# A change to a kernel

A Trainium2 kernel in Tile for eight cores. Each change is traced through the code before it is run; then its result is given, and at the end why.

## The inputs

From the reference program:

~~~python
kernel_name = 'mk_adaln_attn_ffn_d1_seqx_r8_5ad9c4'
~~~

The reference program's inputs, by name, type and shape, before any split over the cores:

~~~text
x: bfloat16 [128, 32, 256]
cond_2048: bfloat16 [128, 256]
L0_cond_rms_weight: bfloat16 [256]
L0_cond_Wk: bfloat16 [256, 256]
L0_cond_Wo: bfloat16 [256, 256]
L0_cond_ln_gamma: bfloat16 [256]
L0_cond_ln_beta: bfloat16 [256]
L0_attn_W_attn: bfloat16 [256, 768]
L0_attn_b_attn: bfloat16 [768]
L0_attn_W_proj: bfloat16 [256, 256]
L0_attn_b_proj: bfloat16 [256]
L0_cond2_W_ih: bfloat16 [256, 768]
L0_cond2_W_hh: bfloat16 [256, 768]
L0_cond2_b_ih: bfloat16 [768]
L0_cond2_b_hh: bfloat16 [768]
L0_ffn_weight: bfloat16 [256, 256]
L0_ffn_scale_weight: bfloat16 [256]
L0_ffn_bias: bfloat16 [256]
~~~

## The kernel

This version passes the check below.

~~~python
import numpy as np
import ml_dtypes
from concourse import bass, mybir
BF = mybir.dt.bfloat16
F32 = mybir.dt.float32
AF = mybir.ActivationFunctionType
OP = mybir.AluOpType
AX = mybir.AxisListType
ROUNDS = [(0, 16), (16, 16)]
CHUNKS = [(0, 8), (8, 8), (16, 8), (24, 4), (28, 1), (29, 2), (31, 1)]
def input_shard_spec():
    return {"x": (("core_a", "core_b", "hbm"), None, None)}
def _pack(d):
    off, arrs, o = {}, [], 0
    for k, a in d.items():
        a = np.asarray(a, dtype=np.float32)
        off[k] = (o, a.shape[1])
        arrs.append(a)
        o += a.shape[1]
    return off, np.concatenate(arrs, axis=1)
def _consts():
    p = np.arange(128)[:, None]
    c = np.arange(512)[None, :]
    c32, c128 = c[:, :32], c[:, :128]
    first = {"BS": (p // 4 == c32), "I128": (p == c128)}
    key, m = p % 32, 2.0 ** (-(8.0 / 32) * 1)
    val = np.where(key <= c32, (key - c32) * m, -30000.0).astype(np.float32)
    hi = val.astype(ml_dtypes.bfloat16).astype(np.float32)
    sel = np.zeros((128, 4))
    sel[0, 0] = sel[0, 2] = sel[1, 2] = sel[0, 3] = 1.0
    sel[1, 1] = sel[1, 3] = 0.5
    second = {
        "TM": (p // 8 == c // 32),
        "I32R": (p % 32 == c128 % 32),
        "I32X": (p % 32 == c // 16),
        "G4": (p // 32 == c128 // 32),
        "ONE32": (p // 32 == c32 // 8),
        "BB": np.where(p < 32, hi, np.where((p < 64) & (key <= c32), val - hi, 0.0)),
        "SEL": sel,
        "FQ": (p // 64 == c32 // 16) & (p % 16 == c32 % 16),
    }
    f = {
        "GM": (p // 8 == c128 // 8),
        "MS": (p % 8 == c[:, :8]),
        "MH": np.where((p // 8) % 4 == c[:, :4], 8.0 ** -0.5, 0.0),
        "MR": (p // 32 == c[:, :4]),
        "MJ": ((p // 16) % 4 == c[:, :4]),
        "EPS": np.full((128, 1), 1e-6),
    }
    (o1, a1), (o2, a2), (o3, a3) = _pack(first), _pack(second), _pack(f)
    return o1, a1.astype(ml_dtypes.bfloat16), o2, a2.astype(ml_dtypes.bfloat16), o3, a3
def kernel(tc, ins, outs):
    nc = tc.nc
    out = outs[0]
    x, cond = ins["x"], ins["cond_2048"]
    o1, a1, o2, a2, o3, a3 = _consts()
    c1_d = nc.inline_tensor(a1, name="c_first")
    c2_d = nc.inline_tensor(a2, name="c_second")
    cf_d = nc.inline_tensor(a3, name="c_f32")
    ET = mybir.EngineType
    with (
        tc.sbuf_pool(name="w", bufs=1) as W,
        tc.sbuf_pool(name="st", bufs=2) as ST,
        tc.psum_pool(name="ps", bufs=1) as PS,
        tc.manual_schedule(engines={ET.PE, ET.Activation, ET.DVE, ET.Pool}),
    ):
        def bank(i, shape=(128, 512), dt=F32):
            return PS.tile(list(shape), dt, tag="b%d" % i, name="b%d" % i)
        def mm(o, l, r, start, stop=True, tp=None):
            nc.tensor.matmul(o, l, r, start=start, stop=stop, skip_group_check=True, tile_position=tp)
        xt = W.tile([128, 4, 256], BF, name="xt")
        c1 = W.tile([128, a1.shape[1]], BF, name="c1")
        c2 = W.tile([128, a2.shape[1]], BF, name="c2")
        cf = W.tile([128, a3.shape[1]], F32, name="cf")
        wk = W.tile([128, 2, 256], BF, name="wk")
        wo = W.tile([128, 2, 256], BF, name="wo")
        watt = W.tile([128, 2, 768], BF, name="watt")
        wproj = W.tile([128, 2, 256], BF, name="wproj")
        wih = W.tile([128, 2, 768], BF, name="wih")
        whh = W.tile([128, 2, 768], BF, name="whh")
        wff = W.tile([128, 2, 256], BF, name="wff")
        wrow = W.tile([2, 128], BF, name="wrow")
        qrow = W.tile([2, 128], BF, name="qrow")
        vrow = W.tile([14, 128], BF, name="vrow")
        brow = W.tile([128, 768], BF, name="brow")
        frow = W.tile([128, 256], BF, name="frow")
        h0r = W.tile([16, 256], BF, name="h0r")
        def wview(n):
            return ins[n].rearrange("(k p) n -> p k n", p=128)
        def rows(n):
            return ins[n].rearrange("(n p) -> n p", p=128)
        def row(n):
            return ins[n].rearrange("(o n) -> o n", o=1)
        zt = W.tile([128, 512], BF, name="zt")
        nc.vector.memset(zt[:], 0.0)
        nc.sync.dma_start(out=xt[:], in_=x.rearrange("(g b) t e -> (b t) g e", g=4))
        nc.scalar.dma_start(out=c1[:], in_=c1_d[:, :])
        nc.sync.dma_start(out=wk[:], in_=wview("L0_cond_Wk"))
        nc.gpsimd.dma_start(out=wrow[:], in_=rows("L0_cond_rms_weight"))
        nc.gpsimd.dma_start(out=qrow[:], in_=cond[1:2, :].rearrange("o (n p) -> (o n) p", p=128))
        nc.sync.dma_start(out=cf[:], in_=cf_d[:, :])
        nc.scalar.preload_act_table_set("natural_log_exp_and_others")
        nc.sync.dma_start(out=wo[:], in_=wview("L0_cond_Wo"))
        nc.sync.dma_start(out=c2[:], in_=c2_d[:, :])
        nc.sync.dma_start(out=watt[:], in_=wview("L0_attn_W_attn"))
        for i, (n, k) in enumerate((("L0_cond_ln_gamma", 2), ("L0_cond_ln_beta", 2), ("L0_attn_b_attn", 6),
                                    ("L0_attn_b_proj", 2), ("L0_ffn_scale_weight", 2))):
            o = (0, 2, 4, 10, 12)[i]
            nc.gpsimd.dma_start(out=vrow[o:o + k, :], in_=rows(n))
        for i in range(4):
            nc.vector.memset(brow[:, i * 192:(i + 1) * 192], 0.0)
        nc.vector.memset(frow[:], 0.0)
        RR = [W.tile([128, 32], F32, name="R%d" % i) for i in range(4)]
        for r in RR:
            nc.vector.memset(r[:], 0.0)
        nc.sync.dma_start(out=wproj[:], in_=wview("L0_attn_W_proj"))
        nc.sync.dma_start(out=wih[:], in_=wview("L0_cond2_W_ih"))
        nc.sync.dma_start(out=whh[:], in_=wview("L0_cond2_W_hh"))
        nc.gpsimd.dma_start(out=wff[:], in_=wview("L0_ffn_weight"))
        nc.sync.dma_start(out=brow[0:1, :], in_=row("L0_cond2_b_ih"))
        nc.sync.dma_start(out=brow[1:2, :], in_=row("L0_cond2_b_hh"))
        nc.sync.dma_start(out=frow[0:1, :], in_=row("L0_ffn_bias"))
        pid = nc.sync.partition_id()
        nc.sync.dma_start(out=h0r[:], in_=cond[bass.ds(pid * 16, 16), :])
        def C(k):
            src, (o, n) = (c1, o1[k]) if k in o1 else (c2, o2[k])
            return src[:, o:o + n]
        def Cf(k):
            o, n = o3[k]
            return cf[:, o:o + n]
        I128 = C("I128")
        wb = bank(3)
        def warm(n, cols=512):
            for _ in range(n):
                mm(wb[:, 0:cols], zt[:, 0:128], zt[:, 0:cols], start=True)
        whq = W.tile([128, 2, 768], BF, name="whq")
        whn = W.tile([128, 2, 768], BF, name="whn")
        wfs = W.tile([128, 2, 256], BF, name="wfs")
        for dst, gate, f in ((whq, 0, 0.25), (whq, 1, 0.5), (whq, 2, 0.125), (whn, 0, -0.5), (whn, 2, -0.25)):
            gs = slice(gate * 256, gate * 256 + 256)
            nc.gpsimd.tensor_scalar(dst[:, :, gs], whh[:, :, gs], f, 1.0, op0=OP.mult, op1=OP.mult)
        warm(99, 32)
        brp = [bank(kk) for kk in range(2)]
        for kk in range(2):
            for g in range(4):
                mm(brp[kk][:, g * 32: g * 32 + 32],
                   xt[:, g, kk * 128:(kk + 1) * 128], C("BS"), start=(g == 0))
        brT = W.tile([128, 2, 128], BF, name="brT")
        nc.vector.tensor_copy(brT[:, 0, :], brp[0][:, 0:128])
        nc.scalar.copy(brT[:, 1, :], brp[1][:, 0:128])
        wkT = W.tile([128, 2, 256], BF, name="wkT")
        woT = W.tile([128, 2, 256], BF, name="woT")
        def transpose_w(src, tags):
            tps = [bank(tag, (128, 1024), BF) for tag in tags]
            for hk in range(2):
                for ok in range(2):
                    nc.tensor.transpose(tps[hk][:, ok * 128: ok * 128 + 128],
                                        src[:, ok, hk * 128:(hk + 1) * 128], I128)
            return tps
        tpw = transpose_w(wk, (7, 6))
        nc.vector.tensor_copy(wkT[:, 0, :], tpw[0][:, 0:256])
        nc.scalar.copy(wkT[:, 1, :], tpw[1][:, 0:256])
        wqr = W.tile([2, 128], BF, name="wqr")
        nc.vector.tensor_mul(wqr[:], wrow[:], qrow[:])
        kp = bank(1)
        for kk in range(2):
            mm(kp[:, 0:256], brT[:, kk, :], wkT[:, kk, :], start=(kk == 0))
        sq = W.tile([128, 256], BF, name="sq")
        ssq = W.tile([128, 1], F32, name="ssq")
        nc.scalar.activation(sq[:], kp[:, 0:256], AF.Square, accum_out=ssq[:])
        wqp = bank(5, (128, 1024), BF)
        nc.tensor.transpose(wqp[:, 0:2], wqr[:], I128[:2, :2])
        wq = W.tile([128, 2], BF, name="wq")
        nc.vector.tensor_copy(wq[:], wqp[:, 0:2])
        vv = bank(5)
        for hk in range(2):
            for ok in range(2):
                mm(vv[:, hk:hk + 1], wk[:, ok, hk * 128:(hk + 1) * 128], wq[:, ok:ok + 1],
                   start=(hk == 0 and ok == 0))
        vvs = W.tile([128, 2], BF, name="vvs")
        nc.vector.tensor_copy(vvs[:], vv[:, 0:2])
        for kk in range(2):
            mm(vv[:, 8:9], brT[:, kk, :], vvs[:, kk:kk + 1], start=False)
        tpo = transpose_w(wo, (4, 0))
        num = W.tile([128, 1], F32, name="num")
        nc.vector.tensor_copy(num[:], vv[:, 8:9])
        lr = W.tile([128, 1], F32, name="lr")
        rr = W.tile([128, 1], F32, name="rr")
        nc.scalar.activation(lr[:], ssq[:], AF.Ln, scale=1.0 / 256, bias=Cf("EPS"))
        nc.scalar.activation(rr[:], lr[:], AF.Exp, scale=-0.5)
        sr = W.tile([128, 8], F32, name="sr")
        nc.vector.tensor_scalar(sr[:], Cf("MS"), rr[:], num[:], op0=OP.mult, op1=OP.mult)
        sc = W.tile([128, 1], F32, name="sc")
        nc.vector.tensor_mul(sc[:], rr[:], num[:])
        nc.scalar.copy(woT[:, 0, :], tpo[0][:, 0:256])
        nc.vector.tensor_copy(woT[:, 1, :], tpo[1][:, 0:256])
        sp = bank(1)
        mm(sp[:, 0:8], Cf("GM"), sr[:], start=True)
        bwp = bank(2)
        for kk in range(2):
            mm(bwp[:, 0:256], brT[:, kk, :], woT[:, kk, :], start=(kk == 0))
        nm = W.tile([128, 1], F32, name="nm")
        nc.vector.tensor_reduce(nm[:], sp[:, 0:8], axis=AX.X, op=OP.max, negate=True)
        ee = W.tile([128, 8], F32, name="ee")
        den = W.tile([128, 1], F32, name="den")
        es = W.tile([128, 1], F32, name="es")
        nc.scalar.activation(ee[:], sp[:, 0:8], AF.Exp, bias=nm[:], accum_out=den[:])
        nc.scalar.activation(es[:], sc[:], AF.Exp, bias=nm[:])
        brWo = W.tile([128, 256], BF, name="brWo")
        nc.vector.tensor_copy(brWo[:], bwp[:, 0:256])
        xp = [bank(4 + g) for g in range(4)]
        for g in range(4):
            mm(xp[g][:, 0:256], I128, xt[:, g, :], start=True)
        rden = W.tile([128, 1], F32, name="rden")
        nc.vector.reciprocal(rden[:], den[:])
        brWoS = W.tile([128, 256], BF, name="brWoS")
        nc.vector.tensor_scalar(brWoS[:], brWo[:], es[:], rden[:], op0=OP.mult, op1=OP.mult)
        TM = C("TM")
        mv = W.tile([128, 4, 2], F32, name="mv")
        bs = W.tile([128, 4, 6], F32, name="bs")
        lv = W.tile([128, 4], F32, name="lv")
        rs = W.tile([128, 4], F32, name="rs")
        nmr = W.tile([128, 4], F32, name="nmr")
        xh = W.tile([128, 4, 256], BF, name="xh")
        for g in range(4):
            mm(xp[g][:, 0:256], TM[:, g * 128:(g + 1) * 128], brWoS[:], start=False)
        vp = bank(2, (128, 1024), BF)
        nc.tensor.transpose(vp[:, 0:14], vrow[:], I128[:14, :14])
        warm(4)
        def rstd(p):
            s = slice(2 * p, 2 * p + 2)
            nc.scalar.activation(lv[:, s], mv[:, s, 1], AF.Ln, bias=Cf("EPS"))
            nc.scalar.activation(rs[:, s], lv[:, s], AF.Exp, scale=-0.5)
        def nmr_dve(g):
            s = slice(g, g + 1)
            nc.vector.scalar_tensor_tensor(nmr[:, s], mv[:, g, 0:1], -1.0, rs[:, s], op0=OP.mult, op1=OP.mult)
        def xh_act(g):
            s = slice(g, g + 1)
            nc.scalar.activation(xh[:, g, :], xp[g][:, 0:256], AF.Identity, bias=nmr[:, s], scale=rs[:, s])
        def xh_dve(g):
            s = slice(g, g + 1)
            nc.vector.tensor_scalar(xh[:, g, :], xp[g][:, 0:256], mv[:, g, 0:1], rs[:, s], op0=OP.subtract, op1=OP.mult)
        tpk = {}
        def xh_tr(g):
            h, o = g // 2, (g % 2) * 128
            for kk in range(2):
                if (h, kk) not in tpk:
                    tpk[h, kk] = bank(2 * h + kk, (128, 1024), BF)
                nc.tensor.transpose(tpk[h, kk][:, o:o + 128], xh[:, g, kk * 128:(kk + 1) * 128], I128)
        x1T = W.tile([128, 2, 512], BF, name="x1T")
        vc = W.tile([128, 14], F32, name="vc")
        gam, bet = vc[:, 0:2], vc[:, 2:4]
        def x1_half(h):
            cs = slice(h * 256, h * 256 + 256)
            nc.scalar.activation(x1T[:, 0, cs], tpk[h, 0][:, 0:256], AF.Identity, bias=bet[:, 0:1], scale=gam[:, 0:1])
            nc.vector.tensor_scalar(x1T[:, 1, cs], tpk[h, 1][:, 0:256], gam[:, 1:2], bet[:, 1:2], op0=OP.mult, op1=OP.add)
        def bst(g):
            nc.vector.bn_stats(bs[:, g, :], xp[g][:, 0:256])
        def bag(g):
            nc.vector.bn_aggr(mv[:, g, :], bs[:, g, :])
        bv = W.tile([128, 2], BF, name="bv")
        bp = W.tile([128, 2], F32, name="bp")
        bst(0)
        bst(1)
        bag(0)
        nc.vector.tensor_copy(vc[:], vp[:, 0:14])
        bag(1)
        rstd(0)
        bst(2)
        bst(3)
        nc.vector.tensor_copy(bv[:], vc[:, 8:10])
        nmr_dve(0)
        bag(2)
        bag(3)
        xh_act(0)
        xh_dve(1)
        misc = bank(2)
        for ok in range(2):
            for ik in range(2):
                mm(misc[:, ok:ok + 1], wproj[:, ik, ok * 128:ok * 128 + 128], bv[:, ik:ik + 1],
                   start=(ok == 0 and ik == 0))
        xh_tr(0)
        xh_tr(1)
        rstd(1)
        nc.vector.tensor_add(bp[:], misc[:, 0:2], vc[:, 10:12])
        nmr_dve(3)
        xh_dve(2)
        xh_act(3)
        x1_half(0)
        xh_tr(2)
        xh_tr(3)
        x1_half(1)
        qT = W.tile([128, 2, 512], BF, name="qT")
        kT = W.tile([128, 2, 512], BF, name="kT")
        kbd = W.tile([128, 2, 16, 4, 32], BF, name="kbd")
        pk0, pq0 = [bank(4), bank(0)], [bank(6), bank(1)]
        pk1, pq1 = bank(5), bank(7)
        def qk_mm(dst, off, h, start):
            cs = slice(h * 256, h * 256 + 256)
            for kk in range(2):
                mm(dst, watt[:, kk, off:off + 128], x1T[:, kk, cs], start=(kk == 0 and start))
        for h in range(2):
            qk_mm(pk0[h][:, 0:256], 256, h, True)
            qk_mm(pq0[h][:, 0:256], 0, h, True)
        for d, o in ((pk1, 384), (pq1, 128)):
            for h in range(2):
                qk_mm(d[:, h * 256:h * 256 + 256], o, h, h == 0)
        h0 = W.tile([128, 2, 16], BF, name="h0")
        h0q = W.tile([128, 2, 16], BF, name="h0q")
        for h in range(2):
            cs = slice(h * 256, h * 256 + 256)
            nc.scalar.activation(kT[:, 0, cs], pk0[h][:, 0:256], AF.Identity, bias=vc[:, 6:7])
            nc.vector.tensor_scalar(qT[:, 0, cs], pq0[h][:, 0:256], vc[:, 4:5], None, op0=OP.add)
        nc.scalar.activation(kT[:, 1, :], pk1[:], AF.Identity, bias=vc[:, 7:8])
        def h0_mm(bk):
            hp = bank(bk, (128, 1024), BF)
            for kk in range(2):
                nc.tensor.transpose(hp[:, kk * 16:kk * 16 + 16], h0r[:, kk * 128:(kk + 1) * 128], I128[:16, :16])
            return hp
        def h0_e(hp):
            v = hp[:, 0:32].rearrange("p (k b) -> p k b", k=2)
            nc.scalar.activation(h0[:], v, AF.Copy, scale=2.0)
            nc.scalar.activation(h0q[:], v, AF.Copy, scale=4.0)
        def kexp(hf, h, eng):
            src = kT[:, hf, :].rearrange("p (b k) -> p b k", k=32)
            if eng == "p":
                nc.gpsimd.tensor_scalar(kbd[:, hf, :, h, :], src, Cf("MH")[:, h:h + 1], 1.0, op0=OP.mult, op1=OP.mult)
            else:
                nc.vector.tensor_scalar(kbd[:, hf, :, h, :], src, Cf("MH")[:, h:h + 1], None, op0=OP.mult)
        qx = [W.tile([128, 32, 4, nq], BF, name="qx%d" % r) for r, (q0, nq) in enumerate(ROUNDS)]
        def qexp(r, hfs=(0, 1), eng="v", js=range(4)):
            q0, nq = ROUNDS[r]
            lo, hi = hfs[0] * 16, hfs[-1] * 16 + 16
            for j in js:
                src = qT[:].rearrange("p f (b q) -> p (f b) q", q=32)[:, lo:hi, q0:q0 + nq]
                if eng == "s":
                    nc.scalar.activation(qx[r][:, lo:hi, j, :], src, AF.Copy, scale=Cf("MR")[:, j:j + 1])
                elif eng == "p":
                    nc.gpsimd.tensor_scalar(qx[r][:, lo:hi, j, :], src, Cf("MR")[:, j:j + 1], 1.0, op0=OP.mult, op1=OP.mult)
                else:
                    nc.vector.tensor_scalar(qx[r][:, lo:hi, j, :], src, Cf("MR")[:, j:j + 1], None, op0=OP.mult)
        for h in range(4):
            kexp(0, h, "v" if h < 3 else "p")
        qexp(0, (0,), "v", (0, 1))
        qexp(0, (0,), "p", (2,))
        qexp(0, (0,), "s", (3,))
        kexp(1, 2, "p")
        kexp(1, 3, "p")
        kexp(1, 0, "v")
        kexp(1, 1, "v")
        vcm = W.tile([128, 1024], BF, name="vcm")
        vbd = W.tile([128, 128, 4, 8], BF, name="vbd")
        def v_proj(g):
            pv = bank(4 + g)
            for bb in range(8):
                b = g * 8 + bb
                for kk in range(2):
                    for r in range(4):
                        wv = watt[:, kk, 512:768].rearrange("p (j h d) -> p j h d", h=4, d=8)[:, :, r, :]
                        mm(pv[32 * r:32 * r + 32, bb * 64:bb * 64 + 64],
                           x1T[:, kk, b * 32:b * 32 + 32], wv, start=(bb == 0 and kk == 0), tp=(0, 32 * r))
            return pv
        def v_evac(g, pv):
            nc.scalar.copy(vcm[:, g * 512:(g + 1) * 512], pv[:])
        def vmask(g, r, eng):
            src = vcm[:, g * 512:(g + 1) * 512].rearrange("p (u d) -> p u d", d=8)
            dst = vbd[:, g * 64:(g + 1) * 64, r, :]
            if eng == "s":
                nc.scalar.activation(dst, src, AF.Copy, scale=Cf("MR")[:, r:r + 1])
            elif eng == "v":
                nc.vector.tensor_scalar(dst, src, Cf("MR")[:, r:r + 1], None, op0=OP.mult)
            else:
                nc.gpsimd.tensor_scalar(dst, src, Cf("MR")[:, r:r + 1], 1.0, op0=OP.mult, op1=OP.mult)
        I32R, I32X = C("I32R"), C("I32X")
        P = [W.tile([128, 32, 4, nq], BF, name="P%d" % r) for r, (q0, nq) in enumerate(ROUNDS)]
        Pf = [p[:].rearrange("p f j q -> p (f j q)") for p in P]
        S, dgs, mxs = {}, {}, {}
        def s_bias(r, i, bk):
            q0, nq = ROUNDS[r]
            S[r, i] = bank(bk)
            mm(S[r, i][:].rearrange("p (f q) -> p f q", q=nq), I32R,
               C("BB")[:, q0:q0 + nq].unsqueeze(1).to_broadcast([128, 512 // nq, nq]), start=True)
        def s_mm(r, i):
            q0, nq = ROUNDS[r]
            n = 4 * nq
            for k in range(512 // n):
                f = i * (512 // n) + k
                mm(S[r, i][:, k * n:(k + 1) * n], kbd[:, f // 16, f % 16, :, :].rearrange("p h k -> p (h k)"),
                   qx[r][:, f, :, :].rearrange("p j q -> p (j q)"), start=False)
        def smax(r, i, part=None):
            if (r, i) not in mxs:
                mxs[r, i] = W.tile([128, 16], BF, name="mx%d%d" % (r, i))
            gs = slice(0, 16) if part is None else slice(part * 8, part * 8 + 8)
            nc.vector.tensor_reduce(mxs[r, i][:, gs], S[r, i][:].rearrange("p (b q) -> p b q", q=32)[:, gs, :],
                                    axis=AX.X, op=OP.max, apply_transpose=True, negate=True)
        def sdg(r, i, eng):
            dg = ST.tile([128, 32, 16], BF, name="dg", bufs=4)
            (nc.gpsimd if eng == "p" else nc.vector).tensor_tensor(
                dg[:], mxs[r, i][:].unsqueeze(1).to_broadcast([128, 32, 16]),
                I32X.rearrange("p (q b) -> p q b", b=16), op=OP.mult)
            dgs[r, i] = dg
        def g4(r, i):
            mm(S[r, i][:].rearrange("p (b q) -> p b q", q=32), C("G4"),
               dgs[r, i][:].rearrange("p q b -> p b q"), start=False)
        def pexp(r, i):
            nc.scalar.activation(Pf[r][:, i * 512:(i + 1) * 512], S[r, i][:], AF.Exp)
        wfT = W.tile([128, 2, 256], BF, name="wfT")
        wfq = W.tile([128, 2, 256], BF, name="wfq")
        wfn = W.tile([128, 2, 256], BF, name="wfn")
        attnT = [W.tile([128, 2, 16 * nq], BF, name="attnT%d" % r) for r, (q0, nq) in enumerate(ROUNDS)]
        xnT = W.tile([128, 2, 512], BF, name="xnT")
        AT, RI, SU_, PR = {}, {}, {}, {}
        def su_mm(r, hf, bk):
            q0, nq = ROUNDS[r]
            SU_[r, hf] = bank(bk)
            for j in range(4):
                mm(SU_[r, hf][32 * j:32 * j + 32, 0:16 * nq].rearrange("p (f q) -> p f q", q=nq), C("ONE32"),
                   P[r][:, hf * 16:hf * 16 + 16, j, :], start=True, tp=(0, 32 * j))
        def at_mm(r, hf, bk, bs_=range(16)):
            q0, nq = ROUNDS[r]
            shared = r == 1 and hf == 1
            if shared:
                AT[r, hf] = AT[r, 0][:, 256:512]
            elif bk is not None:
                AT[r, hf] = bank(bk)
            for b in bs_:
                for j in range(4):
                    u = b * 8 + hf * 4 + j
                    f = hf * 16 + b
                    mm(AT[r, hf][32 * j:32 * j + 32, b * nq:(b + 1) * nq],
                       vbd[:, u, :, :].rearrange("p h d -> p (h d)"),
                       P[r][:, f, j, :], start=(b == 0 and not shared), tp=(0, 32 * j))
        LS = {}
        def rinv_ln(r, hf):
            sl = SU_[r, hf][:, 0:16 * ROUNDS[r][1]]
            nc.scalar.activation(sl, sl, AF.Ln)
        def rinv_exp(r, hf):
            n = 16 * ROUNDS[r][1]
            RI[r, hf] = W.tile([128, n], F32, name="ri%d%d" % (r, hf))
            nc.scalar.activation(RI[r, hf][:], SU_[r, hf][:, 0:n], AF.Exp, scale=-1.0)
        RC, RP = {}, {}
        def sums(r, bk):
            nq = ROUNDS[r][1]
            RP[r] = bank(bk)
            for s in range(nq):
                mm(RP[r][:, s * 4:s * 4 + 4], Pf[r][:, s * 128:(s + 1) * 128],
                   C("G4").rearrange("p (h k) -> p h k", k=32)[:, :, 0], start=(s == 0))
        def recip(r, half):
            n = 4 * ROUNDS[r][1]
            if r not in RC:
                RC[r] = (W.tile([128, n], F32, name="rc%d" % r), W.tile([128, n // 4, 4, 4, 8], BF, name="rcx%d" % r))
            cs, ss = slice(half * n // 2, (half + 1) * n // 2), slice(half * n // 8, (half + 1) * n // 8)
            nc.vector.reciprocal(RC[r][0][:, cs], RP[r][:, cs])
            src = RC[r][0][:, cs].rearrange("p (s h) -> p s h", h=4).unsqueeze(3).to_broadcast([128, n // 8, 4, 8])
            for j in range(4):
                nc.gpsimd.tensor_scalar(RC[r][1][:, ss, j, :, :], src, Cf("MJ")[:, j:j + 1], 1.0, op0=OP.mult, op1=OP.mult)
        def spread(r, half, bk=None):
            nq = ROUNDS[r][1]
            if half == 0:
                RP[r, 0] = bank(bk)
            for s in range(half * nq // 2, (half + 1) * nq // 2):
                mm(RP[r, 0][:, s * 32:s * 32 + 32].rearrange("p (f q) -> p f q", q=nq),
                   RC[r][1][:, s].rearrange("p j h d -> p (j h d)"),
                   C("FQ").rearrange("p (f q) -> p f q", q=nq), start=(s == 0))
        def spread_e(r, hf):
            n = 16 * ROUNDS[r][1]
            RI[r, hf] = W.tile([128, n], F32, name="ri%d%d" % (r, hf))
            nc.scalar.copy(RI[r, hf][:], RP[r, 0][:, hf * n:(hf + 1) * n])
        def norm(r, hf):
            n = 16 * ROUNDS[r][1]
            nc.vector.tensor_tensor(attnT[r][:, hf, :], AT[r, hf][:, 0:n], RI[r, hf][:, 0:n], op=OP.mult)
        def proj_x(r, ok, bk=None):
            q0, nq = ROUNDS[r]
            n = 16 * nq
            PR[r, ok] = bank(bk)[:, 0:n]
            for g in range(4):
                mm(PR[r, ok][:, g * 4 * nq:(g + 1) * 4 * nq].rearrange("p (b t) -> p b t", t=nq),
                   xt[:, g, ok * 128:(ok + 1) * 128],
                   I128.rearrange("p (b t) -> p b t", t=32)[:, :, q0:q0 + nq], start=(g == 0))
        def proj_xx(r, bk):
            q0, nq = ROUNDS[r]
            n = 16 * nq
            tile = bank(bk)
            for ok in range(2):
                PR[r, ok] = tile[:, ok * n:(ok + 1) * n]
                for g in range(4):
                    mm(PR[r, ok][:, g * 4 * nq:(g + 1) * 4 * nq].rearrange("p (b t) -> p b t", t=nq),
                       xt[:, g, ok * 128:(ok + 1) * 128],
                       I128.rearrange("p (b t) -> p b t", t=32)[:, :, q0:q0 + nq], start=(g == 0 and ok == 0))
        def proj_w(r, ok, ik):
            mm(PR[r, ok], wproj[:, ik, ok * 128:(ok + 1) * 128], attnT[r][:, ik, :], start=False)
        def proj_e(r, ok, eng, lo=0, n=None):
            q0, nq = ROUNDS[r]
            n = nq if n is None else n
            dst = xnT[:, ok, (q0 + lo) * 16:(q0 + lo + n) * 16].rearrange("p (t b) -> p t b", b=16)
            src = PR[r, ok].rearrange("p (b t) -> p t b", t=nq)[:, lo:lo + n, :]
            if eng == "s":
                nc.scalar.activation(dst, src, AF.Identity, bias=bp[:, ok:ok + 1])
            else:
                nc.vector.tensor_scalar(dst, src, bp[:, ok:ok + 1], None, op0=OP.add)
        SEL = C("SEL")
        hs = W.tile([128, 2, 512], BF, name="hs")
        gbk = {}
        def ones(i, n):
            return SEL[:, i:i + 1].to_broadcast([128, n]).rearrange("p (s b) -> p s b", b=16)
        def r_bias(m, bk):
            gbk[0, m] = bank(bk)
            mm(gbk[0, m][:].rearrange("p (s b) -> p s b", b=16), brow[:, m * 128:m * 128 + 128], ones(2, 512), start=True)
        def r_x(s0, ns, kks=(0, 1), ms=(0, 1)):
            for m in ms:
                for kk in kks:
                    mm(gbk[0, m][:, s0 * 16:(s0 + ns) * 16], wih[:, kk, m * 128:m * 128 + 128],
                       xnT[:, kk, s0 * 16:(s0 + ns) * 16], start=False)
        def z_view(k, half):
            return gbk[1, k][:].rearrange("p (s m b) -> p s m b", m=2, b=16)[:, half * 8:half * 8 + 8]
        vb = W.tile([128, 6], F32, name="vb")
        def vb_mm(bk):
            tp = bank(bk)
            for m in range(2):
                mm(tp[:, m:m + 1], brow[:, 256 + m * 128:384 + m * 128], SEL[:, 2:3], start=(m == 0))
                mm(tp[:, 2 + 2 * m:4 + 2 * m], brow[:, 512 + m * 128:640 + m * 128], SEL[:, 1:4:2], start=False)
            return tp
        def copy(eng, dst, src):
            if eng == "s":
                nc.scalar.copy(dst, src)
            else:
                nc.vector.tensor_copy(dst, src)
        def z_seed(k, half, eng, bk=None):
            if bk is not None:
                gbk[1, k] = bank(bk)
            copy(eng, z_view(k, half), vb[:, 0:2].unsqueeze(1).unsqueeze(3).to_broadcast([128, 8, 2, 16]))
        def z_bias(k, half, start=False):
            for m in range(2):
                mm(z_view(k, half)[:, :, m, :], brow[:, 256 + m * 128:384 + m * 128], ones(2, 128), start=start and m == 0)
        def pair_seed(k, bk, ns, eng):
            gbk[2, k] = bank(bk)
            copy(eng, pair_view(k)[:, 0:ns],
                 vb[:, 2:6].rearrange("p (m two) -> p m two", two=2).unsqueeze(1).unsqueeze(3).to_broadcast([128, ns, 2, 16, 2]))
        def pair_bias(k, s0):
            n = (8 - s0) * 16
            for m in range(2):
                for two in range(2):
                    mm(pair_view(k)[:, s0:, m, :, two], brow[:, 512 + m * 128:640 + m * 128], ones((1, 3)[two], n), start=False)
        def z_x(t0, kks=(0, 1), n=8):
            v = gbk[1, (t0 // 8) % 2][:].rearrange("p (s m b) -> p s m b", m=2, b=16)
            s0 = (t0 // 16) * 8 + t0 % 8
            for m in range(2):
                for kk in kks:
                    mm(v[:, s0:s0 + n, m, :], wih[:, kk, 256 + m * 128:256 + m * 128 + 128],
                       xnT[:, kk, t0 * 16:(t0 + n) * 16].rearrange("p (s b) -> p s b", b=16), start=False)
        def pair_view(k):
            return gbk[2, k][:].rearrange("p (s m b two) -> p s m b two", m=2, b=16, two=2)
        def pair_x(k, kks=(0, 1), s0=0, n=8):
            for m in range(2):
                for kk in kks:
                    mm(pair_view(k)[:, s0:s0 + n, m, :, 1], wih[:, kk, 512 + m * 128:512 + m * 128 + 128],
                       xnT[:, kk, k * 128 + s0 * 16:k * 128 + (s0 + n) * 16].rearrange("p (s b) -> p s b", b=16),
                       start=False)
        pv0 = v_proj(0)
        nc.scalar.activation(qT[:, 1, :], pq1[:], AF.Identity, bias=vc[:, 5:6])
        for i in range(2):
            s_bias(0, i, i)
            s_mm(0, i)
        s_bias(0, 2, 2)
        pv1 = v_proj(1)
        qexp(0, (1,), "v", (0,))
        qexp(0, (1,), "s", (2, 3))
        smax(0, 0)
        qexp(0, (1,), "v", (1,))
        v_evac(0, pv0)
        v_evac(1, pv1)
        s_mm(0, 2)
        s_bias(0, 3, 3)
        s_mm(0, 3)
        sdg(0, 0, "p")
        smax(0, 1)
        for g in range(2):
            for r in range(4 if g == 0 else 1):
                vmask(g, r, "p")
        vmask(1, 3, "s")
        qexp(1, (1,), "p")
        g4(0, 0)
        pexp(0, 0)
        smax(0, 2)
        sdg(0, 1, "v")
        sdg(0, 2, "v")
        hp = h0_mm(4)
        h0_e(hp)
        vbp = vb_mm(6)
        nc.scalar.copy(vb[:], vbp[:, 0:6])
        g4(0, 1)
        pexp(0, 1)
        g4(0, 2)
        pexp(0, 2)
        smax(0, 3)
        sdg(0, 3, "v")
        r_bias(0, 7)
        s_bias(1, 1, 5)
        proj_x(0, 0, 6)
        g4(0, 3)
        pexp(0, 3)
        su_mm(0, 0, 0)
        rinv_ln(0, 0)
        rinv_exp(0, 0)
        qexp(1, (0,))
        vmask(1, 1, "v")
        vmask(1, 2, "v")
        s_bias(1, 0, 4)
        s_mm(1, 0)
        su_mm(0, 1, 2)
        rinv_ln(0, 1)
        rinv_exp(0, 1)
        nc.scalar.preload_act_table(AF.Tanh)
        at_mm(0, 0, 1)
        at_mm(0, 1, 3)
        smax(1, 0)
        sdg(1, 0, "p")
        r_bias(1, 0)
        norm(0, 0)
        proj_w(0, 0, 0)
        proj_x(0, 1, 1)
        proj_w(0, 1, 0)
        norm(0, 1)
        pair_seed(0, 3, 4, "v")
        proj_w(0, 0, 1)
        proj_w(0, 1, 1)
        s_mm(1, 1)
        gbk[1, 0] = bank(2)
        z_bias(0, 0, True)
        proj_e(0, 0, "v", 0, 4)
        proj_e(0, 1, "v", 0, 4)
        proj_e(0, 1, "s", 4, 12)
        smax(1, 1, 0)
        smax(1, 1, 1)
        sdg(1, 1, "p")
        for ok in range(2):
            nc.gpsimd.tensor_scalar(wfs[:, ok, :], wff[:, ok, :], vc[:, 12 + ok:13 + ok], 0.5, op0=OP.mult, op1=OP.mult)
        every = [W.tile([128, tn, 256], BF, name="every%d" % i) for i, (t0, tn) in enumerate(CHUNKS)]
        fbk = {}
        with tc.collective(replica_groups=[list(range(8))], shared_outs=[e[:] for e in every],
                           sems=len(CHUNKS)) as cc:
            fill = {e: {t: [] for t in range(34)} for e in "pav"}
            def at(e, t, f, *a):
                fill[e][t].append(lambda: f(*a))
            def run(e, t):
                for f in fill[e][t]:
                    f()
            def sch(t, p=(), act=(), v=()):
                for e, fs in (("p", p), ("a", act), ("v", v)):
                    for f, *args in fs:
                        at(e, t, f, *args)
            def keep(bk, n):
                mm(bank(bk)[:, 0:n], zt[:, 0:128], zt[:, 0:n], start=True)
            def keep_s(i, n):
                mm(S[1, i][:, 0:n], zt[:, 0:128], zt[:, 0:n], start=False)
            sch(0, [(s_bias, 1, 2, 1), (s_mm, 1, 2), (pair_bias, 0, 4)], [(proj_e, 0, 0, "s", 4, 12)], [(smax, 1, 2, 0)])
            sch(1, [(s_bias, 1, 3, 6), (s_mm, 1, 3), (z_x, 4, (0, 1), 4)], v=[(smax, 1, 2, 1), (sdg, 1, 2, "p")])
            sch(2, [(g4, 1, 0), (r_x, 4, 4), (pair_x, 0, (0, 1), 4, 4)], [(pexp, 1, 0)], [(smax, 1, 3, 0)])
            sch(3, [(g4, 1, 1), (at_mm, 1, 0, 4, range(7))], [(pexp, 1, 1)], [(smax, 1, 3, 1), (sdg, 1, 3, "p")])
            sch(4, [(at_mm, 1, 0, None, range(7, 9)), (g4, 1, 2), (keep, 5, 256)], [(pexp, 1, 2)])
            sch(5, [(at_mm, 1, 0, None, range(9, 12)), (g4, 1, 3), (keep, 5, 256)], [(pexp, 1, 3)], [(z_seed, 1, 0, "v", 1)])
            sch(6, [(sums, 1, 5), (keep_s, 3, 128), (z_x, 8)], [(pair_seed, 1, 6, 8, "s")], [(recip, 1, 0)])
            sch(7, [(pair_x, 1), (r_x, 8, 8)], v=[(recip, 1, 1)])
            sch(8, [(at_mm, 1, 0, None, range(12, 16)), (at_mm, 1, 1, None, range(8)), (z_bias, 0, 1)])
            sch(9, [(spread, 1, 0, 5), (at_mm, 1, 1, None, range(8, 16))], [(spread_e, 1, 0)], [(norm, 1, 0)])
            sch(10, [(spread, 1, 1), (proj_xx, 1, 3)], [(spread_e, 1, 1)], [(norm, 1, 1)])
            sch(11, [(proj_w, 1, 0, 0), (proj_w, 1, 1, 0)], [(pair_seed, 2, 5, 8, "s")])
            sch(12, [(proj_w, 1, 0, 1), (proj_w, 1, 1, 1)], [(proj_e, 1, 0, "s")])
            sch(13, [(pair_x, 2, (0,)), (z_x, 16, (0,))], [(proj_e, 1, 1, "s")])
            sch(14, [(pair_x, 2, (1,)), (z_x, 16, (1,))])
            sch(15, [(r_x, 16, 8)])
            sch(17, act=[(pair_seed, 3, 6, 8, "s")])
            sch(18, act=[(z_seed, 1, 1, "s")])
            sch(21, [(pair_x, 3)])
            sch(22, [(z_x, 24)])
            sch(23, [(r_x, 24, 8)])
            def wf_tr():
                fbk["w"] = transpose_w(wfs, (4, 3))
            def wf_e(k):
                nc.scalar.copy(wfT[:, k, :], fbk["w"][k][:, 0:256])
                nc.gpsimd.tensor_scalar(wfq[:, k, :], wfT[:, k, :], 0.5, 1.0, op0=OP.mult, op1=OP.mult)
                nc.gpsimd.tensor_scalar(wfn[:, k, :], wfT[:, k, :], -1.0, 1.0, op0=OP.mult, op1=OP.mult)
            at("p", 16, wf_tr)
            at("a", 16, wf_e, 0)
            at("a", 16, wf_e, 1)
            LAST = len(CHUNKS) - 1
            def halves(ci):
                rows_, fp = CHUNKS[ci][1] * 16, fbk[ci]
                if rows_ <= 32:
                    return [(fp[k % len(fp)][32 * k:32 * k + rows_, 0:128], slice(k * 128, k * 128 + 128), (0, 32 * k))
                            for k in range(2)]
                return [(fp[0][:rows_, 0:256], slice(0, 256), None)]
            def steps(ci):
                t0, tn = CHUNKS[ci]
                return slice(t0 * 16, (t0 + tn) * 16)
            def ffn_bias(ci, bks):
                nt = CHUNKS[ci][1] * 16
                fbk[ci] = [bank(bk) for bk in bks]
                for k, (fp, es, tp) in enumerate(halves(ci)):
                    mm(fp, SEL[:, 0:1].to_broadcast([128, nt]), frow[:, es], start=True, tp=tp)
            def ffn_x(ci):
                hv = halves(ci)
                for kk in range(2):
                    fp, _, tp = hv[kk % len(hv)]
                    mm(fp if tp else fp[:, kk * 128:kk * 128 + 128], xnT[:, kk, steps(ci)], I128, start=False, tp=tp)
            def ffn_mm(ci):
                for kk in range(2):
                    for fp, es, tp in halves(ci):
                        mm(fp, hs[:, kk, steps(ci)], wfT[:, kk, es], start=False, tp=tp)
            def ffn_out(ci):
                t0, tn = CHUNKS[ci]
                mine = W.tile([tn * 16, 256], BF, name="mine%d" % ci)
                for k, (fp, es, tp) in enumerate(halves(ci)):
                    copy("v" if ci == LAST and k == 0 else "s", mine[:, es], fp)
                inc = cc.remote_dma_broadcast_einops(every[ci][:], mine[:], remote_sem=cc.sems[ci],
                                                     repeat="R (t b) e -> S (R b) t e", sizes={"b": 16})
                cc.wait_inc(cc.sems[ci], inc, acquire=[every[ci][:]])
                nc.sync.dma_start(out=out[:, t0:t0 + tn, :], in_=every[ci][:])
            sch(17, [(ffn_bias, 0, (4,)), (ffn_x, 0)])
            sch(18, [(ffn_mm, 0)])
            sch(19, [(ffn_bias, 1, (3,)), (ffn_x, 1)], [(ffn_out, 0)])
            sch(20, [(ffn_mm, 1)], [(ffn_out, 1)])
            sch(24, [(ffn_bias, 2, (4,)), (ffn_x, 2)])
            sch(25, [(ffn_mm, 2)], [(ffn_out, 2)])
            sch(26, [(ffn_bias, 3, (3,)), (ffn_x, 3)])
            sch(27, [(ffn_bias, 4, (4,)), (ffn_x, 4)])
            sch(28, [(ffn_mm, 3)], [(ffn_out, 3)])
            sch(29, [(ffn_mm, 4), (ffn_bias, 5, (3,))], [(ffn_out, 4)])
            sch(30, [(ffn_x, 5), (ffn_bias, 6, (2, 5)), (ffn_x, 6)])
            sch(31, [(ffn_mm, 5)], [(ffn_out, 5)])
            hprev, qcur, nu = h0[:], h0q, None
            for t in range(32):
                rb, zb, pb = (gbk[0, 0], gbk[0, 1]), gbk[1, (t // 8) % 2], gbk[2, t // 8]
                zcol = zb[:].rearrange("p (s m b) -> p s m b", m=2, b=16)[:, (t // 16) * 8 + t % 8]
                rcol = [rb[m][:, t * 16:t * 16 + 16] for m in range(2)]
                pcol = pb[:].rearrange("p (s m b two) -> p s m b two", m=2, b=16, two=2)[:, t % 8]
                def rec(g, w, src, kk, m):
                    l = w[:, kk, g * 256 + m * 128:g * 256 + m * 128 + 128]
                    if g == 2:
                        mm(pcol[:, m], l, src[:, kk, :].unsqueeze(2).to_broadcast([128, 16, 2]), start=False)
                    else:
                        mm(rcol[m] if g == 0 else zcol[:, m, :], l, src[:, kk, :], start=False)
                def seq(w, src, items):
                    for g, kk, m in items:
                        rec(g, w, src, kk, m)
                for g, m in ((2, 0), (2, 1), (0, 0), (0, 1)):
                    seq(whq, qcur, [(g, kk, m) for kk in range(2)])
                if t == 0:
                    for kk in range(2):
                        r_x(0, 4, (kk,))
                        pair_x(0, (kk,), 0, 4)
                    z_x(0, (0, 1), 4)
                if nu is not None:
                    for kk in range(2):
                        seq(whn, nu, [(g, kk, m) for g in (0, 2) for m in range(2)])
                for kk in range(2):
                    for m in range(2):
                        rec(1, whq, hprev, kk, m)
                R = RR[2 * (t % 2):2 * (t % 2) + 2]
                for m in range(2):
                    nc.scalar.activation(R[m][:].rearrange("p (b two) -> p b two", two=2)[:, :, 1], rcol[m],
                                         AF.Tanh, scale=0.5)
                Z = ST.tile([128, 2, 16], F32, name="Z")
                nc.scalar.activation(Z[:], zcol, AF.Tanh, scale=0.5)
                so = [rb[m][:, (t - 2) * 16:t * 16] if t > 1 and t not in (2, 7, 15, 23) else ST.tile([128, 32], F32, name="so%d" % m)[:]
                      for m in range(2)]
                N = []
                for m in range(2):
                    pin = pcol[:, m].rearrange("p b two -> p (b two)")
                    nc.vector.tensor_tensor_scan(so[m], R[m][:], pin, 0.0, op0=OP.mult, op1=OP.add)
                    n = ST.tile([128, 16], F32, name="N%d" % m)
                    nc.scalar.activation(n[:], so[m].rearrange("p (b two) -> p b two", two=2)[:, :, 1], AF.Tanh)
                    N.append(n)
                for e in ("ap", "pa")[min(t, 1)]:
                    run(e, t)
                q = ST.tile([128, 2, 16], BF, name="q")
                nuf = ST.tile([128, 2, 16], BF, name="nuf")
                nc.vector.scalar_tensor_tensor(q[:, :, :], Z[:], 1.0, hprev, op0=OP.add, op1=OP.mult)
                for m in range(2):
                    nc.vector.scalar_tensor_tensor(nuf[:, m, :], Z[:, m, :], -1.0, N[m][:], op0=OP.add, op1=OP.mult)
                hnew = hs[:, :, t * 16:(t + 1) * 16]
                if t == 31:
                    for w, src in ((wfq, q), (wfn, nuf)):
                        for kk in range(2):
                            for fp, es, tp in halves(LAST):
                                mm(fp, src[:, kk, :], w[:, kk, es], start=False, tp=tp)
                    break
                for m in range(2):
                    nc.vector.scalar_tensor_tensor(hnew[:, m, :], q[:, m, :], 0.5, nuf[:, m, :], op0=OP.mult, op1=OP.subtract)
                run("v", t)
                qcur, nu, hprev = q, nuf, hnew
            ffn_out(LAST)
~~~

## The check

Each version is built for the chip and then run in the instruction-level simulator with its race detector on. The run must end, and the outputs must be finite and agree with the reference within bounds. A version can fail by a data race, a semaphore race, a deadlock, NaN or inf, wrong values, a read of memory that it has not written, or a refusal by the build. The simulator fills memory that was never written with NaN and refuses most reads of bytes that still belong to an earlier tile. Tile gives a tile its slot at its first write; tiles of one tag take their slots in the order in which the code first writes them, while other ready work may be reordered; a deadlock over slots is found when the kernel is built.

## Change 1, to the kernel above

~~~diff
--- before.py
+++ after.py
@@ -350,9 +350,12 @@
         kexp(1, 1, "v")
         vcm = W.tile([128, 1024], BF, name="vcm")
         vbd = W.tile([128, 128, 4, 8], BF, name="vbd")
-        def v_proj(g):
-            pv = bank(4 + g)
-            for bb in range(8):
+        pvs = {}
+        def v_proj(g, bbs=range(8)):
+            if g not in pvs:
+                pvs[g] = bank(4 + g)
+            pv = pvs[g]
+            for bb in bbs:
                 b = g * 8 + bb
                 for kk in range(2):
                     for r in range(4):
@@ -477,16 +480,28 @@
                 mm(PR[r, ok][:, g * 4 * nq:(g + 1) * 4 * nq].rearrange("p (b t) -> p b t", t=nq),
                    xt[:, g, ok * 128:(ok + 1) * 128],
                    I128.rearrange("p (b t) -> p b t", t=32)[:, :, q0:q0 + nq], start=(g == 0))
-        def proj_xx(r, bk):
+        def proj_xx(r, bk, oks=(0, 1)):
             q0, nq = ROUNDS[r]
             n = 16 * nq
-            tile = bank(bk)
-            for ok in range(2):
-                PR[r, ok] = tile[:, ok * n:(ok + 1) * n]
+            if 0 in oks:
+                PR[r] = bank(bk)
+            for ok in oks:
+                PR[r, ok] = PR[r][:, ok * n:(ok + 1) * n]
                 for g in range(4):
                     mm(PR[r, ok][:, g * 4 * nq:(g + 1) * 4 * nq].rearrange("p (b t) -> p b t", t=nq),
                        xt[:, g, ok * 128:(ok + 1) * 128],
                        I128.rearrange("p (b t) -> p b t", t=32)[:, :, q0:q0 + nq], start=(g == 0 and ok == 0))
+        cut = [W.tile([128, 16, 4], BF, name="cut0"), W.tile([128, 16, 12], BF, name="cut1")]
+        def norm_cut(i):
+            nq = ROUNDS[0][1]
+            ts = (slice(0, 4), slice(4, 16))[i]
+            nc.vector.tensor_tensor(cut[i][:], AT[0, 1][:, 0:16 * nq].rearrange("p (b t) -> p b t", t=nq)[:, :, ts],
+                                    RI[0, 1][:].rearrange("p (b t) -> p b t", t=nq)[:, :, ts], op=OP.mult)
+        def proj_cut(i, ok):
+            nq = ROUNDS[0][1]
+            ts = (slice(0, 4), slice(4, 16))[i]
+            mm(PR[0, ok].rearrange("p (b t) -> p b t", t=nq)[:, :, ts], wproj[:, 1, ok * 128:(ok + 1) * 128],
+               cut[i][:], start=False)
         def proj_w(r, ok, ik):
             mm(PR[r, ok], wproj[:, ik, ok * 128:(ok + 1) * 128], attnT[r][:, ik, :], start=False)
         def proj_e(r, ok, eng, lo=0, n=None):
@@ -529,18 +544,23 @@
             if bk is not None:
                 gbk[1, k] = bank(bk)
             copy(eng, z_view(k, half), vb[:, 0:2].unsqueeze(1).unsqueeze(3).to_broadcast([128, 8, 2, 16]))
-        def z_bias(k, half, start=False):
+        def z_bias(k, half, s0=0, s1=8, bk=None):
+            if bk is not None:
+                gbk[1, k] = bank(bk)
             for m in range(2):
-                mm(z_view(k, half)[:, :, m, :], brow[:, 256 + m * 128:384 + m * 128], ones(2, 128), start=start and m == 0)
+                mm(z_view(k, half)[:, s0:s1, m, :], brow[:, 256 + m * 128:384 + m * 128], ones(2, 16 * (s1 - s0)),
+                   start=bk is not None and m == 0)
         def pair_seed(k, bk, ns, eng):
             gbk[2, k] = bank(bk)
             copy(eng, pair_view(k)[:, 0:ns],
                  vb[:, 2:6].rearrange("p (m two) -> p m two", two=2).unsqueeze(1).unsqueeze(3).to_broadcast([128, ns, 2, 16, 2]))
-        def pair_bias(k, s0):
-            n = (8 - s0) * 16
+        def pair_bias(k, s0, s1=8, bk=None):
+            if bk is not None:
+                gbk[2, k] = bank(bk)
             for m in range(2):
                 for two in range(2):
-                    mm(pair_view(k)[:, s0:, m, :, two], brow[:, 512 + m * 128:640 + m * 128], ones((1, 3)[two], n), start=False)
+                    mm(pair_view(k)[:, s0:s1, m, :, two], brow[:, 512 + m * 128:640 + m * 128],
+                       ones((1, 3)[two], 16 * (s1 - s0)), start=bk is not None and m == 0 and two == 0)
         def z_x(t0, kks=(0, 1), n=8):
             v = gbk[1, (t0 // 8) % 2][:].rearrange("p (s m b) -> p s m b", m=2, b=16)
             s0 = (t0 // 16) * 8 + t0 % 8
@@ -558,11 +578,13 @@
                        start=False)
         pv0 = v_proj(0)
         nc.scalar.activation(qT[:, 1, :], pq1[:], AF.Identity, bias=vc[:, 5:6])
-        for i in range(2):
-            s_bias(0, i, i)
-            s_mm(0, i)
+        s_bias(0, 0, 0)
+        v_proj(1, range(3))
+        s_mm(0, 0)
+        s_bias(0, 1, 1)
+        s_mm(0, 1)
         s_bias(0, 2, 2)
-        pv1 = v_proj(1)
+        pv1 = v_proj(1, range(3, 8))
         qexp(0, (1,), "v", (0,))
         qexp(0, (1,), "s", (2, 3))
         smax(0, 0)
@@ -596,10 +618,11 @@
         sdg(0, 3, "v")
         r_bias(0, 7)
         s_bias(1, 1, 5)
-        proj_x(0, 0, 6)
+        proj_xx(0, 6, (0,))
         g4(0, 3)
         pexp(0, 3)
         su_mm(0, 0, 0)
+        proj_xx(0, 6, (1,))
         rinv_ln(0, 0)
         rinv_exp(0, 0)
         qexp(1, (0,))
@@ -618,18 +641,16 @@
         r_bias(1, 0)
         norm(0, 0)
         proj_w(0, 0, 0)
-        proj_x(0, 1, 1)
         proj_w(0, 1, 0)
-        norm(0, 1)
-        pair_seed(0, 3, 4, "v")
-        proj_w(0, 0, 1)
-        proj_w(0, 1, 1)
+        norm_cut(0)
+        norm_cut(1)
+        proj_cut(0, 0)
+        proj_cut(0, 1)
+        pair_bias(0, 0, 4, 1)
+        z_bias(0, 0, 0, 4, 2)
         s_mm(1, 1)
-        gbk[1, 0] = bank(2)
-        z_bias(0, 0, True)
         proj_e(0, 0, "v", 0, 4)
         proj_e(0, 1, "v", 0, 4)
-        proj_e(0, 1, "s", 4, 12)
         smax(1, 1, 0)
         smax(1, 1, 1)
         sdg(1, 1, "p")
@@ -653,17 +674,17 @@
                 mm(bank(bk)[:, 0:n], zt[:, 0:128], zt[:, 0:n], start=True)
             def keep_s(i, n):
                 mm(S[1, i][:, 0:n], zt[:, 0:128], zt[:, 0:n], start=False)
-            sch(0, [(s_bias, 1, 2, 1), (s_mm, 1, 2), (pair_bias, 0, 4)], [(proj_e, 0, 0, "s", 4, 12)], [(smax, 1, 2, 0)])
-            sch(1, [(s_bias, 1, 3, 6), (s_mm, 1, 3), (z_x, 4, (0, 1), 4)], v=[(smax, 1, 2, 1), (sdg, 1, 2, "p")])
-            sch(2, [(g4, 1, 0), (r_x, 4, 4), (pair_x, 0, (0, 1), 4, 4)], [(pexp, 1, 0)], [(smax, 1, 3, 0)])
-            sch(3, [(g4, 1, 1), (at_mm, 1, 0, 4, range(7))], [(pexp, 1, 1)], [(smax, 1, 3, 1), (sdg, 1, 3, "p")])
+            sch(0, [(proj_cut, 1, 0), (proj_cut, 1, 1), (s_bias, 1, 2, 3), (s_mm, 1, 2)], [(proj_e, 0, 0, "s", 4, 12)], [(smax, 1, 2, 0)])
+            sch(1, [(s_bias, 1, 3, 6), (s_mm, 1, 3), (pair_bias, 0, 4)], [(proj_e, 0, 1, "s", 4, 12)], v=[(smax, 1, 2, 1), (sdg, 1, 2, "p")])
+            sch(2, [(z_bias, 0, 0, 4, 8), (g4, 1, 0), (z_x, 4, (0, 1), 4), (r_x, 4, 4)], [(pexp, 1, 0)], [(smax, 1, 3, 0)])
+            sch(3, [(g4, 1, 1), (pair_x, 0, (0, 1), 4, 4), (at_mm, 1, 0, 4, range(7))], [(pexp, 1, 1)], [(smax, 1, 3, 1), (sdg, 1, 3, "p")])
             sch(4, [(at_mm, 1, 0, None, range(7, 9)), (g4, 1, 2), (keep, 5, 256)], [(pexp, 1, 2)])
-            sch(5, [(at_mm, 1, 0, None, range(9, 12)), (g4, 1, 3), (keep, 5, 256)], [(pexp, 1, 3)], [(z_seed, 1, 0, "v", 1)])
+            sch(5, [(at_mm, 1, 0, None, range(9, 12)), (g4, 1, 3), (keep, 5, 256)], [(pexp, 1, 3)], [(z_seed, 1, 0, "v", 3)])
             sch(6, [(sums, 1, 5), (keep_s, 3, 128), (z_x, 8)], [(pair_seed, 1, 6, 8, "s")], [(recip, 1, 0)])
             sch(7, [(pair_x, 1), (r_x, 8, 8)], v=[(recip, 1, 1)])
             sch(8, [(at_mm, 1, 0, None, range(12, 16)), (at_mm, 1, 1, None, range(8)), (z_bias, 0, 1)])
             sch(9, [(spread, 1, 0, 5), (at_mm, 1, 1, None, range(8, 16))], [(spread_e, 1, 0)], [(norm, 1, 0)])
-            sch(10, [(spread, 1, 1), (proj_xx, 1, 3)], [(spread_e, 1, 1)], [(norm, 1, 1)])
+            sch(10, [(spread, 1, 1), (proj_xx, 1, 1)], [(spread_e, 1, 1)], [(norm, 1, 1)])
             sch(11, [(proj_w, 1, 0, 0), (proj_w, 1, 1, 0)], [(pair_seed, 2, 5, 8, "s")])
             sch(12, [(proj_w, 1, 0, 1), (proj_w, 1, 1, 1)], [(proj_e, 1, 0, "s")])
             sch(13, [(pair_x, 2, (0,)), (z_x, 16, (0,))], [(proj_e, 1, 1, "s")])
@@ -675,7 +696,7 @@
             sch(22, [(z_x, 24)])
             sch(23, [(r_x, 24, 8)])
             def wf_tr():
-                fbk["w"] = transpose_w(wfs, (4, 3))
+                fbk["w"] = transpose_w(wfs, (4, 1))
             def wf_e(k):
                 nc.scalar.copy(wfT[:, k, :], fbk["w"][k][:, 0:256])
                 nc.gpsimd.tensor_scalar(wfq[:, k, :], wfT[:, k, :], 0.5, 1.0, op0=OP.mult, op1=OP.mult)
@@ -718,14 +739,14 @@
                 nc.sync.dma_start(out=out[:, t0:t0 + tn, :], in_=every[ci][:])
             sch(17, [(ffn_bias, 0, (4,)), (ffn_x, 0)])
             sch(18, [(ffn_mm, 0)])
-            sch(19, [(ffn_bias, 1, (3,)), (ffn_x, 1)], [(ffn_out, 0)])
+            sch(19, [(ffn_bias, 1, (1,)), (ffn_x, 1)], [(ffn_out, 0)])
             sch(20, [(ffn_mm, 1)], [(ffn_out, 1)])
             sch(24, [(ffn_bias, 2, (4,)), (ffn_x, 2)])
             sch(25, [(ffn_mm, 2)], [(ffn_out, 2)])
-            sch(26, [(ffn_bias, 3, (3,)), (ffn_x, 3)])
+            sch(26, [(ffn_bias, 3, (1,)), (ffn_x, 3)])
             sch(27, [(ffn_bias, 4, (4,)), (ffn_x, 4)])
             sch(28, [(ffn_mm, 3)], [(ffn_out, 3)])
-            sch(29, [(ffn_mm, 4), (ffn_bias, 5, (3,))], [(ffn_out, 4)])
+            sch(29, [(ffn_mm, 4), (ffn_bias, 5, (1,))], [(ffn_out, 4)])
             sch(30, [(ffn_x, 5), (ffn_bias, 6, (2, 5)), (ffn_x, 6)])
             sch(31, [(ffn_mm, 5)], [(ffn_out, 5)])
             hprev, qcur, nu = h0[:], h0q, None
@@ -746,9 +767,8 @@
                 for g, m in ((2, 0), (2, 1), (0, 0), (0, 1)):
                     seq(whq, qcur, [(g, kk, m) for kk in range(2)])
                 if t == 0:
-                    for kk in range(2):
-                        r_x(0, 4, (kk,))
-                        pair_x(0, (kk,), 0, 4)
+                    r_x(0, 4)
+                    pair_x(0, (0, 1), 0, 4)
                     z_x(0, (0, 1), 4)
                 if nu is not None:
                     for kk in range(2):
@@ -771,7 +791,7 @@
                     n = ST.tile([128, 16], F32, name="N%d" % m)
                     nc.scalar.activation(n[:], so[m].rearrange("p (b two) -> p b two", two=2)[:, :, 1], AF.Tanh)
                     N.append(n)
-                for e in ("ap", "pa")[min(t, 1)]:
+                for e in "pa":
                     run(e, t)
                 q = ST.tile([128, 2, 16], BF, name="q")
                 nuf = ST.tile([128, 2, 16], BF, name="nuf")
~~~

### Trace

1. The diff by hunk.
- `v_proj` takes `bbs` and caches its tile in `pvs` (tags b4, b5).
- `proj_xx` takes `oks` and keeps its tile in `PR[r]`. New `cut` SBUF tiles [128,16,4] and [128,16,12], `norm_cut`, `proj_cut`.
- `z_bias` and `pair_bias` get a step range and `bk`.
- Group 1 of `v_proj` is split into 3 and 5 batches around `s_mm(0, 0)`.
- Round 0 projection: one bank 6 instead of 6 and 1.
- `norm(0, 1)`, the `pair_seed` in b3 and the second `proj_w` pair give way to cuts; `gbk[2, 0]` moves to b1; `gbk[1, 0]` stays in b2.
- Fills: S[1,2] to b3, `z_seed` to b3, `proj_xx(1)` to b1, `proj_e(0, 1, "s", 4, 12)` to t=1, biases for steps 4-7 to t=1 and 2, `pair_x` 4-7 to t=3.
- `wf_tr` and FFN chunks 1, 3, 5 move from b3 to b1.
- At t=0 `r_x`/`pair_x` are no longer interleaved; fills run "pa" at every t.

2. `v_proj(1, range(3))` makes `pvs[1]` = b5. Is a start flag repeated or lost? The condition `bb == 0 and kk == 0` holds only in the first call, once per quadrant r (0..3). The call with bb 3..7 finds the tile and writes columns 192..511 with clear bits, so kk=0 overwrites and kk=1 adds. b5's old tile `pk1` is read by the `kT[:, 1, :]` activation earlier. `v_evac(1, pv1)` still follows both calls.

3. `proj_xx(0, 6, (0,))` with nq=16: n=256, PR[0,0] is columns 0..255, start at g=0. The call `(1,)` does not enter `bank`, takes columns 256..511 and has no start flag. Does it land on stale data? The PSUM page of the Trainium skill says the first flagged matmul clears the bits of the whole 2 KiB bank on the quadrants written, here all four; so g=0..3 of ok=1 overwrite. Keys `PR[0]` and `PR[0, 0]` do not clash. b6's previous tile `vbp` was copied into `vb` before.

4. `norm_cut(0)` reads AT[0,1] (b3) columns 0..255 as (b t), t 0..3, and RI[0,1] [128,256], the same view; shapes [128,16,4] agree with `cut[0]`. One PSUM and one SBUF input, output SBUF: legal for VectorE. `norm_cut(1)` gives [128,16,12]. Both cut tiles are fully written before `proj_cut`.

5. `proj_cut(0, ok)` adds wproj row half 1 onto t 0..3; the bits there were set by `proj_xx` and `proj_w(0, ok, 0)`, so it accumulates. `proj_e(..., "v", 0, 4)` reads only t 0..3, which is complete. `proj_cut(1, ok)` runs in fill t=0, adding t 4..15. Is the later reader behind it? With "pa", `proj_e(0, 0, "s", 4, 12)` follows it at t=0, and `proj_e(0, 1, "s", 4, 12)` comes at t=1. Nothing else reads `attnT[0][:, 1, :]`, which stays unwritten.

6. `pair_bias(0, 0, 4, 1)`: b1's AT[0,0] was last read by `norm(0, 0)`. Start holds for m=0, two=0 only; the other three write disjoint columns with cleared bits. Columns 0..255 are set. At t=1 `pair_bias(0, 4)` overwrites 256..511. The row constants SEL 1 and 3 are those `vb_mm` uses for the seed, so values agree. `ones(.,64)` is [128,4,16], as is the output.

7. `z_bias(0, 0, 0, 4, 2)`: b2 held SU_[0,1], last read by `rinv_exp(0, 1)`. Columns 0..127 set, m=0 with start. At t=2 `(z_bias, 0, 0, 4, 8)` binds s0=4, s1=8, bk None: columns 128..255 overwritten, then `z_x` for step 4 adds. At t=8 `(z_bias, 0, 1)` writes half 1, bits still clear. The recurrence at t=0..3 touches only its own step's columns.

8. Steps 4-7 inputs. xnT columns from 64 on: kk=0 from `proj_e` at t=0, kk=1 at t=1. `z_x` and `r_x` at t=2, `pair_x` at t=3, all before the matmuls of t=4. At t=0 the three calls use steps 0..3, written by the two DVE `proj_e`. The shared `so` columns avoid t=2, 7, 15, 23, and `r_x(4, 4)` is still at t=2.

9. Bank 3: AT[0,1], then S[1,2] at t=0 after `norm_cut(1)`, then gbk[1,1] at t=5 through `z_seed`, a VectorE write that sets no bits. Are the bits set for `z_x(8)`? `s_bias(1, 2, 3)` writes all 512 columns on 128 partitions, setting them, and no start follows in b3. `pexp(1, 2)` at t=4 is the last read of S[1,2]. `wf_tr` no longer takes b3, so gbk[1,1] can live to t=31.

10. Bank 1: gbk[2,0] is last used at t=7; PR[1] opens at t=10 and is read at 12 and 13; `wf_tr` at 16, read at 16; FFN chunk 1 at 19 (read 20), 3 at 26 (read 28), 5 at 29 (read 31). No overlap. Bank 4 users are unchanged.

11. Bank 6 at t=1. The "p" fill runs `(s_bias, 1, 3, 6)`, whose first write needs PR[0]'s slot; yet `proj_e(0, 1, "s", 4, 12)`, a reader of PR[0], is coded after it, in the "a" fill. Is that a cycle? PR[0] is released after its last accessor, so PE waits for ACT. Ahead of that `proj_e` on ACT at t=1 stand the R and Z tanh, which need only the t=1 recurrence matmuls, issued on PE before `s_bias`, and the N tanh, which need the DVE scans. DVE ahead of those scans has `smax(1, 2, 0)`, needing `s_mm(1, 2)` of t=0, and the t=0 state update. `proj_e` itself needs `proj_cut(1, 1)` of t=0. None sits behind the blocked `s_bias`.

12. So PE stalls until ACT has read b6, and the chain ends. The slot goes at first write, and tag b6's write order is unchanged (PR[0], S[1,3], gbk[2,1]). A scheduler that pinned one global order over all four engines would find no slot there; `tc.manual_schedule` names engines, and the printed lines show no such global order. The read itself is of a tile not yet released, so no stale bytes.

13. Same-bank neighbours: the DVE `proj_e` reads b6 while PE goes on to `proj_cut(1, 0)` there. These are two engines on one tile, so Tile orders them by bank. The rest of the t=0 change is only order: `r_x`, `pair_x` and `z_x` sums commute.

14. Forecast: no bit, slot or shape fault is found. The riskiest access is the late ACT read of b6 after `s_bias(1, 3, 6)` in code; it closes because `proj_e(0, 1, "s", 4, 12)` depends only on PE work issued earlier, with deadlock at build as the remaining doubt. The version is expected to pass.

Verdict before the run: it passes the check (chance of passing: 73 in 100).

### Result

The version passed the check.

## Why change 1 passed

A near version deadlocked:

~~~text
concourse.bass_interp.DeadlockException: Deadlock detected!
Tile b3_1856 (needed by I-1859, InstMatmult from kernel.py::157) is waiting for a slot of tag 'b3' (without tag= or offset=, a tile's tag is its name) of pool 'ps' (bufs=1); all of that tag's slots are held by b3_1271.
If the tiles on a line above must be live at the same time, raise bufs= for their tag or give some of them another tag.
Core 0, ins I-1860, InstMatmult from kernel.py::157 deadlocked waiting for instruction I-1859, InstMatmult from kernel.py::157 to start in instruction I-1860
[cut]
~~~

From that version to this one:

~~~diff
--- before.py
+++ after.py
@@ -697,5 +697,5 @@
             sch(23, [(r_x, 24, 8)])
             def wf_tr():
-                fbk["w"] = transpose_w(wfs, (4, 3))
+                fbk["w"] = transpose_w(wfs, (4, 1))
             def wf_e(k):
                 nc.scalar.copy(wfT[:, k, :], fbk["w"][k][:, 0:256])
~~~

The place most likely to break was bank 3 after `(z_seed, 1, 0, "v", 3)`. That fill at t=5 puts `gbk[1, 1]` in b3, and the tile serves steps 8 to 15 and again 24 to 31, because `zb` is `gbk[1, (t // 8) % 2]`. It is therefore live when `wf_tr` runs at t=16.

`fbk["w"] = transpose_w(wfs, (4, 1))` keeps the transposes off b3. Tag b1 is free by then: `gbk[2, 0]` ends at t=7, and `PR[1]` opens at t=10 and is read at t=12 and 13.

The near version differs only in `(4, 3)`. Its message says b3_1856, needed by a matmult, waits while b3_1271 holds the one slot. Line 157 of the kernel is the `nc.tensor.transpose` in `transpose_w`, and `wf_tr` is the only call that gives it tag b3, so b3_1856 is the second transpose tile; the tile first written before it under that tag is `gbk[1, 1]`, so b3_1271 is that one. That tile still had `z_x` at t=22 and the recurrence's matmuls from t=24, PE work queued behind the blocked transpose. Message and code give the rule: with bufs=1, on an engine whose order `tc.manual_schedule` fixes, a tile cannot open while the old holder's remaining uses stand behind it on the same engine.

In the kernel before change 1, `(4, 3)` was safe because `z_seed` used b1, and b3 held round 1's projection, last read at t=13.

On a chip. No chip run of this version is shown, and a pass in the simulator leaves that open.

The trace in hindsight. The forecast was right. Step 9 decided it: "`wf_tr` no longer takes b3, so gbk[1,1] can live to t=31", with step 10's lifetimes for b1, which recount correctly (t=7, 10, 12, 13, 16, 19, 26, 29).

Steps 11 and 12 left a build-time deadlock over b6 open, where `s_bias(1, 3, 6)` precedes `proj_e(0, 1, "s", 4, 12)` in code. The pass settles it: that last reader sits on ACT and needs no PE work behind the waiting matmul, unlike the near version's b3. Step 12's remark on a global scheduling order rested on unseen scheduler behaviour.

To carry over. When a change moves a long-lived PSUM tile to another tag with bufs=1 under `tc.manual_schedule`, list every later first write under that tag and check that none of the tile's remaining uses stands behind it on the same engine or needs work that does.
